# A change to a kernel

A Trainium2 kernel in Tile. Each change is traced through the code before it is run; then its result is given, and at the end why.

## The inputs

From the reference program:

~~~python
kernel_name = 'mk_conv_seq_d2_conv_nchw256_7e3a4a'
~~~

The reference program's inputs, by name, type and shape:

~~~text
x: float32 [2, 256, 64, 64]
L0_conv_mask: float32 [2, 1, 32, 32]
L0_conv_Wq: float32 [256, 256]
L0_conv_bq: float32 [256]
L0_conv_Wk: float32 [256, 256]
L0_conv_bk: float32 [256]
L0_conv_Wv: float32 [256, 256]
L0_conv_bv: float32 [256]
L0_conv_Wf: float32 [256, 512]
L0_conv_bf: float32 [256]
L1_conv_qkv_w: float32 [256, 768]
L1_conv_qkv_b: float32 [768]
L1_conv_out_w: float32 [256, 256]
L1_conv_out_b: float32 [256]
L1_conv_ca_w1: float32 [256, 64]
L1_conv_ca_b1: float32 [64]
L1_conv_ca_w2: float32 [64, 256]
L1_conv_ca_b2: float32 [256]
L1_conv_sa_w1: float32 [64, 4, 7, 7]
L1_conv_sa_b1: float32 [64]
L1_conv_bn1_g: float32 [64]
L1_conv_bn1_b: float32 [64]
L1_conv_bn1_m: float32 [64]
L1_conv_bn1_v: float32 [64]
L1_conv_sa_w2: float32 [256, 1, 7, 7]
L1_conv_sa_b2: float32 [256]
L1_conv_bn2_g: float32 [256]
L1_conv_bn2_b: float32 [256]
L1_conv_bn2_m: float32 [256]
L1_conv_bn2_v: float32 [256]
~~~

## The kernel

This version passes the check below. Parts that the changes do not touch are left out, as marked.

~~~python
import math
from collections import deque
from contextlib import ExitStack
import concourse.bass as bass
import concourse.tile as tile
from concourse import mybir
from concourse.masks import make_identity
from concourse._compat import with_exitstack
F32 = mybir.dt.float32
I32 = mybir.dt.int32
AF = mybir.ActivationFunctionType
ALU = mybir.AluOpType
AX = mybir.AxisListType
PSUM = bass.MemoryType.PSUM
B, C, H, W = 2, 256, 64, 64
N = H * W
P = 128
KC = C // P
CH = 512
NCHUNK = N // CH
HEADS0, HD0 = 8, 32
NPAIR = HEADS0 // 2
HG = 4
NMB = N // P
PB = 4
NPIECE = NMB // PB
AHEAD = 2
EB = 8
DN = 8
EARLY = 9
HEADS1, HD1 = 4, 64
WS = 8
NW = W // WS
CR = 64
KS, PAD = 7, 3
WP = W + 2 * PAD
RB = 30
BLOCKS = ((0, 0, 24), (17, 24, 40), (34, 40, 64))
HALVES = (slice(0, 64), slice(64, 128))
NG = C // 4
UG = 4
UQ = UG // 4
NU = NG // UG
UW = UG * KS
EPS = 1e-5
ROOM = 4 * len(BLOCKS) * UG * WP
SCALE0 = 1.0 / math.sqrt(HD0)
SAFE = 60.0
@with_exitstack
def conv_seq_kernel(ctx: ExitStack, tc: tile.TileContext, a, out):
    nc = tc.nc
    const = ctx.enter_context(tc.tile_pool(name="const", bufs=1))
    dram = ctx.enter_context(tc.tile_pool(name="dram", bufs=1, space=bass.MemoryType.DRAM))
    psum = ctx.enter_context(ExitStack())
    ps = {}
    def psum_layout(name, pairs, ones):
        psum.close()
        for k, n in (("pair", pairs), ("one", ones)):
            ps[k] = psum.enter_context(
                tc.tile_pool(name=f"ps{name}{k}", bufs=n, space=PSUM)
            )
    def psum2(name):
        return ps["pair"].tile([P, 2, CH], F32, tag="s", name=name)
    def psum1(name):
        return ps["one"].tile([P, CH], F32, tag="h", name=name)
    psum_layout("0", 3, 2)
    ident = const.tile([P, P], F32, name="ident")
    make_identity(nc, ident)
    ones = const.tile([P, P], F32, name="ones")
    nc.gpsimd.memset(ones, 1.0)
    headsum = const.tile([P, 32], F32, name="headsum")
# ... lines 72 to 74 left out
    keysum = const.tile([P, HEADS0, 4, HEADS0], F32, name="keysum")
# ... lines 76 to 78 left out
    foldsum = const.tile([P, 3, 4, HEADS0], F32, name="foldsum")
    nc.gpsimd.memset(foldsum, 0.0)
    for h in range(HEADS0):
        n, rows = (0, 32) if h < HG else (1 + (h - HG) // 2, 64)
        p = rows * (h % HG if h < HG else h % 2)
        nc.gpsimd.memset(foldsum[p : p + rows, n, :, h : h + 1], 1.0)
    foldsum = foldsum.rearrange("p n i h -> p n (i h)")
    xo = const.tile([P, KC, WS, WP], F32, name="xo")
    nc.gpsimd.memset(xo, 0.0)
    cbias1 = const.tile([P, NU], F32, name="cbias1")
    q_s = {
        (b, c): dram.tile([P, KC * CH], F32, name=f"qs_{b}_{c}")
        for b in range(B)
        for c in range(NCHUNK)
    }
    inv_s = {
        (b, c): dram.tile([HG, KC, 4, P], F32, name=f"invs_{b}_{c}")
        for b in range(B)
        for c in range(NCHUNK)
    }
    mask_s = dram.tile([B, NCHUNK, CH], F32, name="masks")
    x_s = dram.tile([B, len(BLOCKS), P, NG, WP], F32, name="xs")
    w_s = dram.tile([NU, P, 2 * 32 * UW], F32, name="ws")
    k_s, v_s = (
        {
            (b, g, p): dram.tile([P, PB * P], F32, name=f"{n}s_{b}_{g}_{p}")
# ... lines 105 to 111 left out
    def weight(name, shape, src):
        t = const.tile(shape, F32, name=name)
        pending.append((t, src))
        return t
    wf = weight("WfT", [P, 2 * KC, C], a["WfT"].rearrange("(k p) o -> p k o", p=P))
# ... lines 117 to 124 left out
    cb1 = const.tile([P, 1], F32, name="ca_b1")
    cw2 = const.tile([P, C], F32, name="ca_w2")
    for h in range(2):
        pending.append((cb1[64 * h : 64 * h + 64], a["ca_b1"]))
        pending.append((cw2[64 * h : 64 * h + 64], a["ca_w2"]))
    zero_s = dram.tile([P, 2 * 32 * UW], F32, name="zeros")
    r1_s = dram.tile([32 + 4, NU, UW], F32, name="r1s")
    r2_s = dram.tile([32 + 4, NU, 4, UW // 4], F32, name="r2s")
    def prepare(mk, cwp):
        h2 = H // 2
        m3s, mhs = [], []
        for b in range(B):
            m3 = mk.tile([h2, 3, h2 + 2], F32, tag="m3", name=f"m3_{b}")
# ... lines 138 to 144 left out
            nc.gpsimd.dma_start(m3[h2 - 1 : h2, 2, 1 : h2 + 1], a["mask"][b][h2 - 1 : h2, :])
            m3s.append(m3)
        rows = 32 + 4
        bn1 = cwp.tile([rows, NG, 5], F32, name="bn1")
# ... lines 149 to 151 left out
        raw1 = cwp.tile([rows, NG, KS], F32, name="raw1")
# ... lines 153 to 156 left out
        bj = cwp.tile([P, NU, 5], F32, name="bj")
# ... lines 158 to 160 left out
        bn2 = cwp.tile([rows, 2, 16, 10], F32, name="bn2")
# ... lines 162 to 170 left out
        raw2 = cwp.tile([rows, 16, 4, KS], F32, name="raw2")
# ... lines 172 to 177 left out
        m1 = cwp.tile([rows, NG, KS], F32, name="m1")
        nc.gpsimd.memset(m1, 0.0)
        m2 = cwp.tile([rows, NU, 4, UQ, KS], F32, name="m2")
        nc.gpsimd.memset(m2, 0.0)
        zero = cwp.tile([P, 2 * 32 * UW], F32, name="zero")
# ... lines 183 to 191 left out
        for b, m3 in enumerate(m3s):
            nc.vector.tensor_copy(m3[:, :, 0:1], m3[:, :, 1:2])
            nc.vector.tensor_copy(m3[:, :, h2 + 1 : h2 + 2], m3[:, :, h2 : h2 + 1])
            mid = mk.tile([h2, h2 + 2], F32, tag="mid", name=f"mid_{b}")
            nc.vector.tensor_scalar_mul(mid, m3[:, 1], 0.75)
            mv = mk.tile([h2, 2, h2 + 2], F32, tag="mv", name=f"mv_{b}")
            mh = mk.tile([h2, 2, h2, 2], F32, tag="mh", name=f"mh_{b}")
# ... lines 199 to 202 left out
            m75 = mk.tile([h2, 2, h2], F32, tag="m75", name=f"m75_{b}")
            nc.vector.tensor_scalar_mul(m75, mv[:, :, 1 : h2 + 1], 0.75)
            for o in range(2):
                nc.vector.scalar_tensor_tensor(
                    mh[:, :, :, o], mv[:, :, 2 * o : 2 * o + h2], 0.25, m75, ALU.mult, ALU.add
                )
            for c in range(NCHUNK):
                dst = mask_s[b, c].rearrange("(w r o x) -> o r w x", w=NW, r=4, o=2)
                for o in range(2):
# ... lines 212 to 229 left out
        ):
            g, beta, mean, var, cbias = (t[:, :, i] for i in range(5))
            sc, sh = (cwp.tile(list(g.shape), F32, name=name + i) for i in ("_sc", "_sh"))
            nc.vector.tensor_scalar_add(sc, var, EPS)
            norms.append((g, beta, mean, cbias, sc, sh))
        for n in norms:
            nc.scalar.activation(n[4], n[4], AF.Sqrt)
# ... lines 237 to 243 left out
        (sc1, _), (_, shj), (sc2, sh2) = (n[4:] for n in norms)
# ... lines 245 to 278 left out
    def spread(row, n):
        f = row.shape[-1]
        return row.rearrange("p u f -> u p f").to_broadcast([NU, n, f])
# ... lines 282 to 310 left out
    nm = const.tile([P, B * NCHUNK // 4], F32, name="nm")
    flag = const.tile([1, 1], I32, name="flag")
    warm = const.tile([1, 1], F32, name="warm")
    with (
        tc.tile_pool(name="mk", bufs=2) as mk,
        tc.tile_pool(name="w0", bufs=1) as w0,
        tc.tile_pool(name="st0", bufs=2) as st0,
        tc.tile_pool(name="x0", bufs=1) as x0,
        tc.tile_pool(name="cw", bufs=1) as cwp,
        tc.manual_schedule(),
    ):
        wqk = []
        for n in ("WqT", "WkT", "WvT"):
            t = w0.tile([P, KC, C], F32, name=n)
            nc.scalar.dma_start(t, a[n].rearrange("(k p) o -> p k o", p=P))
            wqk.append(t)
        wq, wk, wv = wqk
        bias = {}
        for n in ("bq", "bk"):
            t = w0.tile([P, KC], F32, name=n)
# ... lines 331 to 333 left out
            bias[n] = t
        chunks = [(b, c) for b in range(B) for c in range(NCHUNK)]
        xs0 = []
        def load_chunk():
            if len(xs0) == len(chunks):
                return
            b, c = chunks[len(xs0)]
            x = x0.tile([P, KC, CH], F32, name=f"x0_{b}_{c}")
            src = a["x"][b].rearrange("(k p) h w -> p k (h w)", p=P)
            nc.sync.dma_start(x, src[:, :, c * CH : (c + 1) * CH])
            xs0.append(x)
        def norms(i, tops):
            s = psum1(f"nrm_{i}")
            for n in range(2 * KC):
                s_ = s[32 * n : 32 * n + 32, 0 : CH // 4]
                nc.tensor.matmul(
                    s_, headsum, tops[:, n].rearrange("p c n -> p (c n)"), start=True, stop=True
                )
            nc.vector.tensor_reduce(nm[:, i : i + 1], s[:, 0 : CH // 4], AX.X, ALU.max)
        prepared = prepare(mk, cwp)
        next(prepared)
        for _ in range(3):
            load_chunk()
        last = None
        for i, (b, c) in enumerate(chunks):
            load_chunk()
            x = xs0[i]
            sq = st0.tile([P, 2 * KC, CH], F32, tag="sq", name=f"sq_{b}_{c}")
            if i % 4 == 0:
                tops = st0.tile([P, 2 * KC, 4, CH // 16], F32, tag="top16", name=f"top16_{i}")
            for n, w in (("q", wq), ("k", wk)):
# ... lines 365 to 377 left out
                t = st0.tile([P, KC, CH], F32, tag=n, name=f"{n}st_{b}_{c}")
                bt = bias["b" + n]
                for g in range(KC):
                    nc.scalar.activation(
                        t[:, g, :], s[:, g, :], AF.Identity, bias=bt[:, g : g + 1]
                    )
                nc.scalar.activation(sq[:, 0:KC] if n == "q" else sq[:, KC:], t, AF.Square)
                if n == "q":
                    nc.sync.dma_start(q_s[b, c], t.rearrange("p g n -> p (g n)"))
                else:
                    for g in range(KC):
                        nc.sync.dma_start(k_s[b, g, c], t[:, g, :])
            nc.vector.tensor_reduce(
                tops[:, :, i % 4], sq.rearrange("p g (n f) -> p g n f", f=16), AX.X, ALU.max
            )
            if i and i % 4 == 0:
                norms(i // 4 - 1, last)
            last = tops
# ... lines 396 to 399 left out
        top = w0.tile([P, 1], F32, name="top")
        for i, (b, c) in enumerate(chunks):
# ... lines 402 to 412 left out
            v = st0.tile([P, KC, 4, P], F32, tag="v", name=f"vst_{b}_{c}")
# ... lines 414 to 422 left out
            elif i == 1:
                nc.tensor.matmul(row[0:1, 0:P], top, ident, start=True, stop=True)
                qk2 = w0.tile([1, 2], F32, name="qk2")
                nc.vector.tensor_reduce(
                    qk2, row[0:1, 0:P].rearrange("p (i r) -> p i r", i=2), AX.X, ALU.max
                )
                prod = w0.tile([1, 1], F32, name="prod")
# ... lines 430 to 444 left out
        for _ in prepared:
            pass
    psum.close()
    def by_columns(out, weights, x, start, stop):
        for o in range(0, weights.shape[-1], 32):
            nc.tensor.matmul(
                out[o : o + 32], weights[:, o : o + 32], x, start=start, stop=stop
            )
    def pipeline(arm, shifted, pools):
        fp, xpool, gp, wp, avp, ctx_conv = pools
        cpool = ctx_conv.enter_context(tc.tile_pool(name=f"conv{arm}", bufs=1))
        ep = ctx_conv.enter_context(tc.tile_pool(name=f"e{arm}", bufs=EB))
        att = ExitStack()
        kvp = att.enter_context(tc.tile_pool(name=f"kv{arm}", bufs=AHEAD + 1))
        qp = att.enter_context(tc.tile_pool(name=f"q{arm}", bufs=2))
        psum_layout(f"att{arm}", 2, 3)
        slots = [
            (b, c, g, m)
            for b in range(B)
            for c in range(NCHUNK)
            for g in range(KC)
            for m in range(NMB)
        ]
        kts, vts, qts, xts, fts, mts, folds = {}, {}, {}, {}, {}, {}, {}
        es, acc, first, totals = {}, {}, {}, {}
        now = [0]
        later = deque()
        stages = deque()
        def at(delay, action):
            later.append((now[0] + delay, action))
        def load_piece(n):
            if n * PB >= len(slots):
                return
            b, c, g, m = slots[n * PB]
            p = m // PB
            nm_ = f"{arm}_{b}_{c}_{g}_{p}"
            k = kvp.tile([P, PB * P], F32, tag="k", name=f"k{nm_}")
            nc.sync.dma_start(k, k_s[b, g, p])
            v = kvp.tile([P, PB, P], F32, tag="v", name=f"v{nm_}")
            nc.sync.dma_start(v, v_s[b, g, p].rearrange("p (m d) -> p m d", m=PB))
            kts[b, c, g, p], vts[b, c, g, p] = k, v
        def load_q(b, c):
            q = qp.tile([P, KC, CH], F32, tag="q", name=f"q{arm}_{b}_{c}")
            nc.sync.dma_start(q, q_s[b, c].rearrange("p (g n) -> p g n", g=KC))
            qts[b, c] = q
        def load_x(b, c):
            x = xpool.tile([P, KC, CH], F32, tag="x", name=f"x{arm}_{b}_{c}")
            src = a["x"][b].rearrange("(k p) h w -> p k (h w)", p=P)
            nc.sync.dma_start(x, src[:, :, c * CH : (c + 1) * CH])
            xts[b, c] = x
            mc = gp.tile([P, CH], F32, tag="mc", name=f"mc{arm}_{b}_{c}")
            nc.sync.dma_start(mc, mask_s[b, c].partition_broadcast(P))
            mts[b, c] = mc
        def row_max(b, c, g):
            q = qts[b, c]
            mx = gp.tile([P, 4, HG, NCHUNK], F32, tag="mx", name=f"mx{arm}_{b}_{c}_{g}")
            for p in range(NPIECE):
                k = kvp.tile([P, PB * P], F32, tag="k", name=f"kx{arm}_{b}_{c}_{g}_{p}")
                nc.sync.dma_start(k, k_s[b, g, p])
                for nb in range(4):
                    for hh in range(2):
                        s = psum2(f"s1{arm}_{b}_{c}_{g}_{nb}_{p}_{hh}")
                        for h in range(2):
                            j = 2 * hh + h
                            r = slice(32 * j, 32 * j + 32)
                            nc.tensor.matmul(
                                s[:, h, :],
                                q[r, g, nb * P : (nb + 1) * P],
                                k[r, :],
                                start=True,
                                stop=True,
                            )
                        nc.vector.tensor_reduce(
                            mx[:, nb, 2 * hh : 2 * hh + 2, p], s, AX.X, ALU.max
                        )
            neg = gp.tile([P, 4, HG], F32, tag="neg", name=f"neg{arm}_{b}_{c}_{g}")
            nc.vector.tensor_reduce(neg, mx, AX.X, ALU.max, negate=True)
            rows = gp.tile([P, CH], F32, tag="rows", name=f"rows{arm}_{b}_{c}_{g}")
            for j in range(HG):
                s = psum2(f"sh{arm}_{b}_{c}_{g}_{j}")
                r = slice(32 * j, 32 * j + 1)
                for nb in range(4):
                    nc.tensor.matmul(
                        s[r, 0, nb * P : (nb + 1) * P],
                        neg[:, nb, j : j + 1],
                        ident,
                        start=True,
                        stop=True,
                    )
                nc.vector.tensor_copy(rows[r, :], s[r, 0, :])
            return rows
        shift = [None]
        def scores(i):
            b, c, g, m = slots[i]
            if shifted and m == 0:
                shift[0] = row_max(b, c, g)
            k, q = kts[b, c, g, m // PB], qts[b, c]
# ... lines 542 to 546 left out
            for j in range(HG):
                r = slice(32 * j, 32 * j + 32)
                for o in HALVES:
                    nc.tensor.matmul(
                        heads[j][o], k[r, cols][:, o], q[r, g, :], start=True, stop=not shifted
                    )
            if shifted:
                for j in range(HG):
                    r = slice(32 * j, 32 * j + 1)
                    for o in HALVES:
                        nc.tensor.matmul(
                            heads[j][o], ones[r, o], shift[0][r, :], start=False, stop=True
                        )
            e = es[i] = ep.tile([P, HG, CH], F32, tag="e", name=f"e{arm}_{i}")
            def exp(tile, h):
                nc.scalar.activation(e[:, h, :], tile, AF.Exp, scale=SCALE0)
            for part in parts[:-1]:
                exp(*part)
            return lambda: exp(*parts[-1])
        def fold(total, b, c, g):
            if g == 0:
                t = cpool.tile([P, 2 * 32 * UW], F32, tag="w0", name=f"fold{arm}_{b}_{c}")
                folds[b, c] = [t[:, n * CH : (n + 1) * CH] for n in range(3)]
            rows = 32 * (g + 1)
            for k in range(P // rows):
                for h in range(HG):
                    dst = folds[b, c][0 if g == 0 else 1 + h // 2]
                    p = rows * (h if g == 0 else h % 2)
                    nc.gpsimd.dma_start(
                        dst[p : p + rows],
                        total[rows * k : rows * k + rows, h, :],
                        accum_op=ALU.add if k else ALU.bypass,
                    )
        def products(i):
            b, c, g, m = slots[i]
            chains = 1 if (b, c) == (B - 1, NCHUNK - 1) else 2
            folded = (b, c) < (B - 1, NCHUNK - 2)
            if m == 0:
                acc[0] = avp.tile([P, CH], F32, tag="av", name=f"av{arm}_{i}")
                acc[1] = ep.tile([P, HG, CH], F32, tag="sum", name=f"sum{arm}_{i}", bufs=3)
                totals[b, c, g] = acc[1]
                if chains == 2:
                    room = cpool.tile([P, ROOM], F32, tag="room", name=f"odd{arm}_{i}")
# ... lines 590 to 595 left out
                nc.tensor.matmul(av[r, :], v[:, m % PB, r], e[:, j, :], start=start, stop=stop)
            e = es.pop(i)
            if m < chains:
                first[m] = e
            else:
                total = acc[1 + m % chains]
                nc.vector.tensor_add(total, first.pop(m % chains, total), e)
            if stop and chains == 2:
                nc.vector.tensor_add(acc[1], acc[1], acc[2])
            if stop:
                if g == 0:
                    fts[b, c] = fp.tile([P, KC, CH], F32, tag="f", name=f"f{arm}_{b}_{c}")
                f = fts[b, c]
                nc.scalar.copy(f[:, g, :], av)
                if folded:
                    fold(totals.pop((b, c, g)), b, c, g)
                if g == 0:
                    return
                both = [] if folded else [totals.pop((b, c, gg)) for gg in range(KC)]
                parts = folds.pop((b, c), [])
                inv = fp.tile([P, P], F32, tag="inv", name=f"inv{arm}_{i}")
                rd = fp.tile([P, KC, 4, P], F32, tag="rd", name=f"rd{arm}_{i}")
                def denominators():
                    s = psum2(f"dn{arm}_{i}")
                    terms = [
                        (keysum[:, h].rearrange("p i h -> p (i h)"), both[h // HG][:, h % HG, :])
                        for h in range(HEADS0 if both else 0)
                    ]
                    terms += [(foldsum[:, n], part) for n, part in enumerate(parts)]
                    for n, (weights, x) in enumerate(terms):
                        for q in range(4):
                            r = slice(32 * q, 32 * q + 32)
                            nc.tensor.matmul(
                                s[r, 0, 0:P],
                                weights,
                                x[:, q * P : (q + 1) * P],
                                start=(n == 0),
                                stop=(n == len(terms) - 1),
                            )
                    nc.scalar.copy(inv, s[:, 0, 0:P])
                def store_inv(engines):
                    for q in range(4):
                        engines[q % len(engines)].dma_start(
                            inv_s[b, c][:, :, q].rearrange("h g n -> g h n"),
                            inv[32 * q : 32 * q + HEADS0],
                        )
                def spread(engines):
                    for h in range(HG):
                        engines[h % len(engines)].dma_start(
                            rd[32 * h : 32 * h + 32].rearrange("p g q n -> p (g q n)"),
                            inv_s[b, c][h].rearrange("g q n -> (g q n)").partition_broadcast(32),
                        )
                late = EB + 1 if (b, c) == (0, 0) else 0
                wait = DN + 2 * folded
                at(wait, denominators)
                at(wait + 1, lambda: nc.vector.reciprocal(inv, inv))
                queues = (nc.gpsimd,)
                if (b, c) == (B - 1, NCHUNK - 1):
                    queues = (nc.sync, nc.gpsimd)
                at(wait + 1, lambda: store_inv(queues))
                at(wait + 1, lambda: spread(queues))
                at(wait + 7 + late, lambda: nc.vector.tensor_mul(f, f, rd.rearrange("p g q n -> p g (q n)")))
        def stage(b, c):
            x, f = xts.pop((b, c)), fts.pop((b, c))
            tag = f"{arm}_{b}_{c}"
            mc = mts.pop((b, c))
            s = psum2(f"hy{tag}")
            t = gp.tile([P, KC, CH], F32, tag="t", name=f"t{tag}")
            x1 = gp.tile([P, KC, CH], F32, tag="x1", name=f"x1{tag}")
            xw = [x[:, kc, :].rearrange("p (r w c) -> p w r c", r=WS, w=NW) for kc in range(KC)]
            for half in range(2):
                for oc in range(KC):
                    for kc in range(KC * half, KC * half + KC):
                        by_columns(
                            s[:, oc, :],
                            wf[:, kc, oc * P : (oc + 1) * P],
                            f[:, kc - KC, :] if half else xw[kc],
                            start=(kc == 0),
                            stop=(kc == 2 * KC - 1),
                        )
            for oc in range(KC):
                nc.scalar.activation(
                    t[:, oc, :], s[:, oc, :], AF.Identity, bias=bf[:, oc : oc + 1]
                )
            for oc in range(KC):
                nc.vector.tensor_mul(t[:, oc, :], t[:, oc, :], mc)
                win = "p (w r c) -> p w r c"
                nc.vector.tensor_add(
                    x1[:, oc, :].rearrange(win, w=NW, r=WS),
                    t[:, oc, :].rearrange(win, w=NW, r=WS),
                    xw[oc],
                )
            nxt = (b, c + 1) if c + 1 < NCHUNK else (b + 1, 0)
            if nxt[0] < B:
                load_x(*nxt)
            yield True
            half = CH // 2
            toks = [slice(half * h, half * h + half) for h in range(2)]
            s = psum2(f"ca1{tag}")
            for kc in range(KC):
                for h in range(2):
                    by_columns(
                        s[64 * h : 64 * h + 64, 0, 0:half],
                        cw1[:, kc, :],
                        x1[:, kc, toks[h]],
                        start=(kc == 0),
                        stop=(kc == KC - 1),
                    )
            gt = gp.tile([P, half], F32, tag="g", name=f"g{tag}")
            nc.scalar.activation(gt, s[:, 0, 0:half], AF.Relu, bias=cb1)
            yield
            s = psum2(f"ca2{tag}")
            for oc in range(KC):
                for h in range(2):
                    r = slice(64 * h, 64 * h + 64)
                    nc.tensor.matmul(
                        s[:, h, half * oc : half * oc + half],
                        cw2[r, oc * P : (oc + 1) * P],
                        gt[r, :],
                        start=True,
                        stop=True,
                    )
            t = gp.tile([P, KC, CH], F32, tag="t", name=f"sg{tag}")
            for oc in range(KC):
                nc.scalar.activation(
                    t[:, oc, :].rearrange("p (h n) -> p h n", h=2),
                    s[:, :, half * oc : half * oc + half],
                    AF.Tanh,
                    bias=cb2[:, oc : oc + 1],
                    scale=0.5,
                )
            u = wp.tile([P, KC, CH], F32, tag="u", name=f"u{tag}")
            nc.vector.scalar_tensor_tensor(u, t, 1.0, x1, ALU.add, ALU.mult)
            yield True
            qks, es_, mxs, sums = [], [], [], []
            def project(hc):
                s = psum2(f"qk{tag}_{hc}")
                for j in range(2):
                    o = (KC * j + hc) * P
                    for kc in range(KC):
                        by_columns(
                            s[:, j, :],
                            wqkv[:, kc, o : o + P],
                            u[:, kc, :],
                            start=(kc == 0),
                            stop=(kc == KC - 1),
                        )
                return s
            def project_out(hc, s):
                qk = wp.tile([P, 2, CH], F32, tag=f"qk{hc}", name=f"qk{tag}_{hc}")
                for j in range(2):
                    n = KC * j + hc
                    nc.scalar.activation(
                        qk[:, j, :],
                        s[:, j, :],
                        AF.Identity,
                        bias=bqkv[:, n : n + 1],
                        scale=0.5 * HD1**-0.5 if j == 0 else 0.5,
                    )
                qks.append(qk)
            def window_scores(hc):
                qk = qks[hc]
                s = psum2(f"sc{tag}_{hc}")
                for t in range(4):
                    for w in range(2):
                        for h in range(2):
                            r = slice(64 * h, 64 * h + 64)
                            p = 64 * ((w + t) % 2)
                            tok = slice(t * P + 64 * w, t * P + 64 * w + 64)
                            nc.tensor.matmul(
                                s[p : p + 64, h, 64 * t : 64 * t + 64],
                                qk[r, 0, tok],
                                qk[r, 1, tok],
                                start=True,
                                stop=True,
                            )
                e = wp.tile([P, 8, 64], F32, tag=f"ew{hc}", name=f"ew{tag}_{hc}")
                nc.scalar.copy(
                    e.rearrange("p (h n) k -> p h (n k)", h=2), s[:, :, 0 : 4 * 64]
                )
                mx = gp.tile([P, 8], F32, tag=f"mxw{hc}", name=f"mxw{tag}_{hc}")
                nc.vector.tensor_reduce(mx, e, AX.X, ALU.max, negate=True)
                es_.append(e)
                mxs.append(mx)
            def window_exp(hc):
                e, mx = es_[hc], mxs[hc]
                rs = gp.tile([P, 8], F32, tag=f"rsw{hc}", name=f"rsw{tag}_{hc}")
                for n in range(8):
                    nc.scalar.activation(
                        e[:, n, :],
                        e[:, n, :],
                        AF.Exp,
                        bias=mx[:, n : n + 1],
                        accum_out=rs[:, n : n + 1],
                    )
                sums.append(rs)
            def normalise(hc):
                e, rs = es_[hc], sums[hc]
                nc.vector.reciprocal(rs, rs)
                nc.vector.tensor_mul(e, e, rs.unsqueeze(2).to_broadcast([P, 8, 64]))
            project_out(0, project(0))
            yield True
            window_scores(0)
            yield
            s = project(1)
            window_exp(0)
            project_out(1, s)
            yield True
            window_scores(1)
            normalise(0)
            yield
            v = wp.tile([P, 4, C], F32, tag="vw", name=f"vw{tag}")
            s = psum2(f"vw{tag}")
            sv = s.rearrange("p a (t o) -> p (a t) o", t=2)
            for t in range(4):
                for kc in range(KC):
                    by_columns(
                        sv[:, t, :],
                        u[:, kc, t * P : (t + 1) * P],
                        wqkv[:, kc, 2 * C : 3 * C],
                        start=(kc == 0),
# ... lines 817 to 819 left out
            nc.scalar.copy(v, sv)
            yield True
            normalise(1)
            yield
            s = psum2(f"pt{tag}")
            st = s.rearrange("p a (t c h q) -> p a t c h q", t=2, c=KC, h=2)
            for hc in range(KC):
                for h in range(2):
                    for tt in range(2):
                        for odd in range(2):
                            for w in range(2):
                                r = slice(64 * w, 64 * w + 64)
                                p = 64 * ((w + odd) % 2)
                                nc.tensor.matmul(
                                    st[r, odd, tt, hc, h, :],
                                    es_[hc][p : p + 64, 4 * h + 2 * tt + odd, :],
                                    ident[p : p + 64, p : p + 64],
                                    start=True,
                                    stop=True,
                                )
            pt = wp.tile([P, 2, 2, KC, 2, 64], F32, tag="pt", name=f"pt{tag}")
            nc.scalar.copy(pt, st)
            yield True
            s = psum2(f"o{tag}")
            o = s.rearrange("p w (a t q) -> p w a t q", a=KC, t=4)
            for hc in range(2):
                for t in range(4):
                    for w in range(2):
                        for h in range(2):
                            n = 2 * hc + h
                            r = slice(64 * w, 64 * w + 64)
                            nc.tensor.matmul(
                                o[64 * h : 64 * h + 64, w, hc, t, :],
                                v[r, t, n * HD1 : (n + 1) * HD1],
                                pt[r, t % 2, t // 2, hc, h, :],
                                start=True,
                                stop=True,
                            )
            ots = []
            for kc in range(KC):
                ot = wp.tile([P, CH], F32, tag=f"ew{kc}", name=f"ot{tag}_{kc}")
                ots.append(ot)
                nc.scalar.activation(
                    ot.rearrange("p (t w q) -> p w t q", t=4, w=2),
# ... lines 864 to 866 left out
                )
            yield True
            s = psum2(f"op{tag}")
            y = gp.tile([P, KC, CH], F32, tag="t", name=f"y{tag}")
# ... lines 871 to 882 left out
            for oc in range(KC):
# ... lines 884 to 888 left out
                for n, (x0, _, _) in enumerate(BLOCKS):
# ... lines 890 to 892 left out
                    for h in range(2):
                        q = 2 * oc + h
                        p = 32 * q + 1 - x0
                        eng = nc.sync if h == 1 and (b, c) == (B - 1, NCHUNK - 1) else nc.gpsimd
                        eng.dma_start(
                            x_s[b, n, p + r0 : p + r1].rearrange("r g w -> g r w"),
                            xo[64 * h : 64 * h + 64, oc, r0 - WS * c : r1 - WS * c, :],
                        )
        items = [(u, (0,)) for u in range(EARLY)] + [(u, (1,)) for u in range(2, EARLY)]
        items += [(u, (0, 1)) for u in range(EARLY, NU - 1)]
        items += [(NU - 1, (0,)), (NU - 1, (1,)), (1, (1,)), (0, (1,))]
        staged, held = [], deque()
        def convolve():
            nb = len(BLOCKS)
            early, xcs, ycs = [], [], []
            room = cpool.tile([P, ROOM], F32, tag="room", name=f"xe{arm}")
            room = room.rearrange("p (k n g w) -> p k n g w", k=4, n=nb, g=UG)
            for k in range(4):
                early.append(room[:, k])
            for k in range(2):
                t = cpool.tile([P, B * nb, WP], F32, name=f"yc{arm}{k}")
                nc.gpsimd.memset(t, 0.0)
                ycs.append(t)
            xs, ws, ys = {}, {}, {}
            weights = deque([*range(1, NU), 1])
            dst = out.rearrange("b (g i) r w -> b i r g w", i=4)
            def load_w(u):
                if u >= NU:
                    return
                n = 2 * 32 * UW
                if u == 0:
                    t = cpool.tile([P, n], F32, tag="w0", name=f"w{arm}{u}")
                else:
                    t = ep.tile([P, HG, CH], F32, tag="e", name=f"w{arm}{u}")
                    t = t.rearrange("p h n -> p (h n)")[:, 0:n]
                nc.sync.dma_start(t, w_s[u])
                ws[u] = t
            def load_x(k):
                u, images = items[k]
                x = xs[k] = early[k % 4] if k < EARLY else xcs[(k - EARLY) % len(xcs)]
                for i, b in enumerate(images):
                    nc.sync.dma_start(
                        x[:, nb * i : nb * i + nb].rearrange("p n g w -> p n (g w)"),
                        x_s[b, :, :, UG * u : UG * u + UG, :].rearrange("n p g w -> p n (g w)"),
                    )
            def load_rows(k):
                while len(xs) < min(k + 1, len(items)) and (
                    staged or B - 1 not in items[len(xs)][1]
                ):
                    load_x(len(xs))
# ... lines 943 to 950 left out
                    for j in range(4):
                        nc.tensor.matmul(
                            s[32 * j : 32 * j + 32, 0 : n * W],
                            w[:, j, d, :],
                            xs[k][:, 0:n, j, d : d + W],
                            start=(d == 0),
                            stop=(d == KS - 1),
                        )
                y = ys[k] = ycs[k % 2]
                nc.scalar.activation(
                    y[:, 0:n, PAD : PAD + W],
                    s[:, 0 : n * W].rearrange("p (n x) -> p n x", x=W),
                    AF.Relu,
                    bias=cbias1[:, u : u + 1],
                )
            def conv2(k):
                u, images = items[k]
                n = nb * len(images)
                y = ys.pop(k)
                w = ws[u][:, 32 * UW :].rearrange("p (m d) -> p d m", d=KS)
                tiles = [psum2(f"c2{arm}{k}_{hh}") for hh in range(2)]
                for d in range(KS):
                    for j in range(4):
                        r = slice(32 * j, 32 * j + 32)
                        for o in HALVES:
                            nc.tensor.matmul(
                                tiles[j // 2][o, j % 2, 0 : n * W],
                                w[r, d, o],
                                y[r, 0:n, d : d + W],
                                start=(d == 0),
                                stop=(d == KS - 1),
                            )
                zs = []
                for m in range(len(images)):
                    z = pool.tile([P, 4, nb * W], F32, tag="z", name=f"z{arm}{k}_{m}", bufs=4)
                    for hh in range(2):
                        nc.scalar.activation(
                            z[:, 2 * hh : 2 * hh + 2, :],
                            tiles[hh][:, :, m * nb * W : (m + 1) * nb * W],
                            AF.Tanh,
                            scale=0.5,
                        )
                    nc.scalar.activation(z, z, AF.Copy, bias=0.25, scale=0.25)
                    zs.append(z.rearrange("p j (n x) -> p j n x", x=W))
                while held:
                    held.popleft()()
                return zs
            def gate(k, zs):
                u, images = items[k]
                for m in range(len(images)):
                    x = xs[k][:, nb * m : nb * m + nb, :, PAD : PAD + W]
                    nc.vector.tensor_mul(zs[m], zs[m], x.rearrange("p n g x -> p g n x"))
            def store(k, zs):
                u, images = items[k]
                engines = (nc.gpsimd, nc.gpsimd, nc.sync)
                if k == len(items) - 1:
                    engines = (nc.scalar, nc.sync)
                elif k == len(items) - 2:
                    engines = (nc.scalar, nc.sync, nc.sync)
                elif k == len(items) - 3:
                    engines = (nc.gpsimd, nc.sync, nc.sync)
                elif len(images) == 2:
                    engines = (nc.gpsimd, nc.sync)
                stores = 0
                for m, b in enumerate(images):
                    for n, (x0, r0, r1) in enumerate(BLOCKS):
                        for i in range(4):
                            p = 32 * i + 1 - x0
                            stores += 1
                            args = (
                                dst[b, i, r0:r1, UG * u : UG * u + UG, :],
                                zs[m][p + r0 : p + r1, :, n, :],
                            )
                            eng = engines[stores % len(engines)]
                            if eng is nc.scalar:
                                held.append(lambda a=args: nc.scalar.dma_start(*a))
                            else:
                                eng.dma_start(*args)
                if k == len(items) - 1:
                    while held:
                        held.popleft()()
            def more():
                if staged and not xcs:
                    for n in range(3):
                        t = ep.tile([P, HG, CH], F32, tag="sum", name=f"xl{arm}{n}", bufs=3)
                        t = t.rearrange("p h n -> p (h n)")[:, 0 : B * nb * UG * WP]
                        xcs.append(t.rearrange("p (n g w) -> p n g w", n=B * nb, g=UG, w=WP))
                    xcs.append(pool.tile([P, B * nb, UG, WP], F32, name=f"xl{arm}3"))
                    for n in (2, 0):
                        xcs.append(room[:, n : n + 2].rearrange("p k n g w -> p (k n) g w"))
                    load_rows(EARLY)
                return bool(xcs)
            load_rows(3)
            load_w(0)
            pool = yield
            for _ in range(4):
                load_w(weights.popleft())
            conv1(0)
            yield
            for k, (u, images) in enumerate(items):
                while len(xs) <= k + 1 < len(items):
                    if not more():
                        yield
                conv1(k + 1)
                yield
                more()
                z = conv2(k)
                yield
                more()
                gate(k, z)
                if xcs:
                    load_rows(min(len(xs) + (k >= EARLY - 1), k + len(xcs)))
                elif k + 4 < EARLY:
                    load_rows(k + 4)
                store(k, z)
                if weights and (weights[0] <= 1 + EB or k >= EARLY + 4):
                    load_w(weights.popleft())
        def run_later():
            for _ in range(len(later)):
                due, action = later.popleft()
                if due <= now[0]:
                    action()
                else:
                    later.append((due, action))
        def run_stages():
            while stages:
                waits = next(stages[0], stages)
                if waits is not stages:
                    return waits
                stages.popleft()
        banded = bands()
        nc.scalar.activation(warm, ones[0:1, 0:1], AF.Exp)
        load_q(0, 0)
        for n in range(AHEAD):
            load_piece(n)
        load_x(0, 0)
        for i in range(2):
            scores(i)()
        for i, (b, c, g, m) in enumerate(slots):
            now[0] = i
            if (b, c, g, m) == (B - 1, NCHUNK - 1, 0, 12):
                for _ in banded:
                    pass
                conv = convolve()
                next(conv)
            if m % PB == 0:
                load_piece(i // PB + AHEAD)
            if g == KC - 1 and m == 0:
                nxt = (b, c + 1) if c + 1 < NCHUNK else (b + 1, 0)
                if nxt[0] < B:
                    load_q(*nxt)
            rest = scores(i + 2) if i + 2 < len(slots) else None
            products(i)
            if rest:
                rest()
            if g == KC - 1 and m == NMB - 1:
                late = EB + 4 if (b, c) == (0, 0) else 0
                at(DN + 8 + ((b, c) < (B - 1, NCHUNK - 2)) + late, lambda b=b, c=c: stages.append(stage(b, c)))
            run_later()
            if i % 5 == 1:
                next(banded, None)
            if i % 4 == 0:
                run_stages()
        psum.close()
        att.close()
        psum_layout(f"conv{arm}", 3, 1)
        conv.send(att.enter_context(tc.tile_pool(name=f"late{arm}", bufs=1)))
        next(conv)
        while later:
            now[0] += 1
            run_later()
            if len(slots) + DN <= now[0] <= len(slots) + DN + 2:
                next(conv)
        while stages:
            if run_stages():
                next(conv)
        staged.append(True)
        for _ in conv:
            pass
        psum.close()
        att.close()
    def arm(name, shifted):
        with (
            tc.tile_pool(name=f"f{name}", bufs=1) as fp,
            tc.tile_pool(name=f"x{name}", bufs=1) as xpool,
            tc.tile_pool(name=f"g{name}", bufs=1) as gp,
            tc.tile_pool(name=f"w{name}", bufs=1) as wp,
            tc.tile_pool(name=f"av{name}", bufs=1, space=PSUM) as avp,
            ExitStack() as ctx_conv,
            tc.manual_schedule(),
        ):
            pipeline(name, shifted, (fp, xpool, gp, wp, avp, ctx_conv))
    safe = nc.values_load(flag[0:1, 0:1], min_val=0, max_val=1)
    with tc.If(safe > 0) as cond:
        arm("a", False)
    with cond.Else():
        arm("b", True)
def _layout(inputs):
    import numpy as np
    t = {k: np.asarray(v) for k, v in inputs.items()}
    l0 = {k[len("L0_conv_") :]: v for k, v in t.items() if k.startswith("L0_conv_")}
    l1 = {k[len("L1_conv_") :]: v for k, v in t.items() if k.startswith("L1_conv_")}
    def cols(v):
        return v.reshape(-1, P).T
    def pairs(v):
        return v.reshape(NPAIR, 2, HD0).transpose(1, 2, 0)
    def shuffled(v):
        v = v.reshape((CR, 2, 2) + v.shape[1:])
        return np.moveaxis(v, (2, 0, 1), (0, 1, 2)).reshape((P, 2) + v.shape[3:])
    bn1 = np.stack([l1[n] for n in ("bn1_g", "bn1_b", "bn1_m", "bn1_v", "sa_b1")], 1)
    bn2 = np.stack([shuffled(l1[n]) for n in ("bn2_g", "bn2_b", "bn2_m", "bn2_v", "sa_b2")], 1)
    arrays = {
        "x": t["x"],
        "mask": l0["mask"][:, 0],
        "WqT": l0["Wq"].T,
        "WkT": l0["Wk"].T,
        "WvT": l0["Wv"].T,
        "WfT": l0["Wf"].T,
        "bq": pairs(l0["bq"]),
        "bk": pairs(l0["bk"]),
        "bv": cols(l0["bv"]),
        "bf": cols(l0["bf"]),
        "qkv_w": l1["qkv_w"],
        "qkv_b": cols(l1["qkv_b"]),
        "out_w": l1["out_w"],
        "out_b": cols(l1["out_b"]),
        "ca_w1": l1["ca_w1"],
        "ca_b1": l1["ca_b1"][:, None],
        "ca_w2": l1["ca_w2"],
        "ca_b2": cols(l1["ca_b2"]),
        "sa_w1": shuffled(l1["sa_w1"].reshape(C, KS * KS)),
        "sa_w2": shuffled(l1["sa_w2"].reshape(C, KS * KS)),
        "bn1": bn1[:, :, None],
        "bn2": bn2,
    }
    return {k: np.ascontiguousarray(v) for k, v in arrays.items()}
def kernel(**inputs):
    import concourse.bacc as bacc
    from concourse.bass_utils import run_bass_kernel_spmd
    arrays = _layout(inputs)
    nc = bacc.Bacc("TRN2", target_bir_lowering=False, num_devices=1)
    aps = {
        k: nc.dram_tensor(f"in_{k}_dram", v.shape, mybir.dt.from_np(v.dtype), kind="ExternalInput").ap()
        for k, v in arrays.items()
    }
    out = nc.dram_tensor("out_0_dram", (B, C, H, W), F32, kind="ExternalOutput").ap()
    with tile.TileContext(nc) as tc:
        conv_seq_kernel(tc, aps, out)
    r = run_bass_kernel_spmd(nc, [{f"in_{k}_dram": v for k, v in arrays.items()}], core_ids=[0])
    return r.results[0]["out_0_dram"]
~~~

## The check

Each version is built for the chip and then run in the instruction-level simulator with its race detector on. The run must end, and the outputs must be finite and agree with the reference within bounds. A version can fail by a data race, a semaphore race, a deadlock, NaN or inf, wrong values, a read of memory that it has not written, or a refusal by the build. The simulator fills memory that was never written with NaN and refuses most reads of bytes that still belong to an earlier tile. Tile gives a tile its slot at its first write; tiles of one tag take their slots in the order in which the code first writes them, while other ready work may be reordered; a deadlock over slots is found when the kernel is built.

## Change 1, to the kernel above

~~~diff
--- before.py
+++ after.py
@@ -703,7 +703,7 @@
                     )
             gt = gp.tile([P, half], F32, tag="g", name=f"g{tag}")
             nc.scalar.activation(gt, s[:, 0, 0:half], AF.Relu, bias=cb1)
-            yield
+            yield True
             s = psum2(f"ca2{tag}")
             for oc in range(KC):
                 for h in range(2):
@@ -1058,13 +1058,19 @@
                 yield
                 more()
                 gate(k, z)
+                if k == 0:
+                    first = z
+                    continue
                 if xcs:
                     load_rows(min(len(xs) + (k >= EARLY - 1), k + len(xcs)))
                 elif k + 4 < EARLY:
                     load_rows(k + 4)
+                if k == 1:
+                    store(0, first)
                 store(k, z)
-                if weights and (weights[0] <= 1 + EB or k >= EARLY + 4):
-                    load_w(weights.popleft())
+                for _ in range(1 + (k <= 2)):
+                    if weights and (weights[0] <= 1 + EB or k >= EARLY + 4):
+                        load_w(weights.popleft())
         def run_later():
             for _ in range(len(later)):
                 due, action = later.popleft()
@@ -1104,8 +1110,10 @@
             if rest:
                 rest()
             if g == KC - 1 and m == NMB - 1:
-                late = EB + 4 if (b, c) == (0, 0) else 0
-                at(DN + 8 + ((b, c) < (B - 1, NCHUNK - 2)) + late, lambda b=b, c=c: stages.append(stage(b, c)))
+                late = 5 if (b, c) < (B - 1, NCHUNK - 2) else 0
+                if (b, c) == (0, 0):
+                    late = EB + 5
+                at(DN + 8 + late, lambda b=b, c=c: stages.append(stage(b, c)))
             run_later()
             if i % 5 == 1:
                 next(banded, None)
~~~

### Trace

1. The diff, hunk by hunk.
- Hunk 1: the yield after the `gt` Relu in `stage` becomes `yield True`. It touches the return value of `run_stages` and the count of `next(conv)` calls in `while stages:`.
- Hunk 2a: at k == 0 `convolve` keeps `first = z` and skips `load_rows`, `store` and `load_w`. `store(0, first)` moves to k == 1. It touches tag "z" (bufs=4), `xs`, `early` (tag "room") and `out`.
- Hunk 2b: the weight load may run twice at k = 1, 2. It touches tag "e" (EB = 8 slots), `weights` and `ws`.
- Hunk 3: the extra delay goes from 1 to 5 for folded chunks other than (0, 0). It touches the time at which `stage` is queued, and so `f`, `x`, `mc`.

2. Hunk 3, timing of the stage against the normalise.
- Folded chunk: `wait = 10`, the mul on `f` is traced at +17. The stage was queued at +17 and is now queued at +21.
- Chunk (0,0): mul at 10+7+9 = 26. Stage before 16+1+12 = 29, now 16+13 = 29.
- Last two chunks: +16, unchanged.
The mul still precedes the stage's first read of `f`.

3. Is the single slot of tag "f" released in time? With i0 the last slot of a chunk, i0 ≡ 63 mod 64. `run_stages` runs at i % 4 == 0, so the first segment runs at i0+21 (before: i0+17). That segment holds all the stage's reads of `f` and of `x`. The next chunk first writes its `f` at i0+32, in `nc.scalar.copy(f[:, g, :], av)`. For (0,0) the segment runs at i0+29. Both are below 32, so the question closes.

4. Does the stage finish inside its window? In the main loop each call runs one segment whatever is yielded. `stage` has 12 yields, so 13 calls, ending at i0+21+48 = i0+69. The next stage begins at i0+85, or at i0+81 for chunk (1,6). No overlap. Chunk (1,6) starts at i0+17 and ends at i0+65, past the main loop's last call at i0+61. This is unchanged, and its last segment runs in `while stages:`.

5. Hunk 1 and the count of conv steps. The yields of `conv` are numbered Y0 (`pool = yield`), Y1 (after `conv1(0)`), then two per item, a and b. `send` reaches Y1, and the following `next` reaches k0a. `while later:` gives three calls: k0b, then gate(0) with k1a, then k1b. In `while stages:` the first call finishes stage (1,6), pops it, and runs the first segment of (1,7), which yields True. True yields of `stage`, before: after hy, ca2, project 0, project 1, vw, pt, o = 7. Now 8. Eight calls from k1b reach k2a, k2b, k3a, k3b, k4a, k4b, k5a, k5b. Before, `staged` was set at k5a. Now it is set at k5b.

6. The count of `xs` on the passing code. `load_rows(3)` gives len 4. At each k with `k + 4 < EARLY`, `load_rows(k + 4)` gives len k+5, up to 9 at k = 4. `more()` does nothing until `staged`.

7. The count on the new code. k = 0 skips the load, so len stays 4. The guard at k = 1 asks 4 <= 2, which is false. At k = 1 `load_rows(5)` loads items 4 and 5, len 6. Item 4 goes to `early[0]`, last read by gate(0). Item 5 goes to `early[1]`, last read by gate(1), traced just above. k = 2, 3, 4 give len 7, 8, 9. The ring of four is respected so far.

8. The `xcs` phase, new. Resuming from k5b, `more()` builds six buffers: three of tag "sum", `xl3`, `room[2:4]`, `room[0:2]`. `load_rows(9)` loads item 9 into xcs[0], len 10. Items 9 to 15 are single-image, `(u, (1,))`. The per-item bound is min(len + (k >= 8), k + 6), and `load_rows(n)` fills to n+1.
- k = 5: min(10, 11) = 10, item 10 into xcs[1], len 11.
- k = 6: min(11, 12), item 11 into xcs[2], len 12.
- k = 7: min(12, 13), item 12 into xcs[3], len 13.
- k = 8: min(14, 14), items 13 and 14, len 15, after `gate(8)`.
Item 13 goes to xcs[4] = early 2 and 3, last held by items 6 and 7, both gated. Item 14 goes to xcs[5] = early 0 and 1, held by item 8, gated just before. Was the old sequence different? There `more()` fired on resuming from k5a, len 10, and k = 5 gave the same min(10, 11). The loads are identical, with item 9's load one segment later. No buffer is overwritten early.

9. Tag "z", four slots. z0 now lives until `store(0, first)` at k = 1. z1 is written in conv2(1), so two are live. `first` is a name of `convolve`, bound before its read at k = 1, and `pipeline`'s `first` dict is not read in `convolve`, so the shadowing is harmless. `store(0, ...)` uses gpsimd and sync and reads SBUF, which is legal. Its rows of `out` belong to u = 0, b = 0 and are written once.

10. The weights, tag "e". `weights` = 1..15, 1 (NU = 16). Four loads after the send take w1..w4. The condition is `weights[0] <= 9` or k >= 13.
- Old: k = 0..4 load w5..w9.
- New: k = 0 none, k = 1 loads w5, w6, k = 2 loads w7, w8, k = 3 loads w9, k = 4 stops at 10.
The set is the same, with w9 one item earlier. Each arrives before use: w5 is needed by conv1(5) at k = 4.

11. Slots for w9. w1..w8 fill eight slots. w9 needs w1's slot. The last printed read of the first w1 is conv2(1), since u = 1 returns only after the reload rebinding `ws[1]`. w9 at k = 3 is traced after conv2(1), so there is no cycle. w2..w9 stay until items 9 to 16. At k = 13 w10 loads, with w2..w6 done. That part is unchanged. The attention `e` tiles were all read in the main loop, before these loads. The head of conv1 is left out, and its use of `ws` is not guessed at.

12. PSUM interleave. The new `next(conv)` falls after ca1's Relu, the last reader of that "s" tile. The pool has three pairs and conv2 takes two. At each True yield every stage PSUM tile has its reader traced: `s = project(1)` is consumed before its yield. conv1 and conv2 drain their own tiles within a segment, so no slot wait points backward.

13. Does conv read `x_s` rows not yet written? Before `staged`, `load_rows` loads only items without image 1. Image 0 was staged long before. The tag "sum" tiles are taken after `denominators` has read `both`. The order "room" then `xe` is unchanged.

14. Weighing. No read precedes its writer and no slot cycle appears. The riskiest new accesses are the double load into `early[0]` and `early[1]` at k = 1, closed by `gate(k, z)` standing above it, and the later stage against the single "f" slot, closed by i0+21 < i0+32. The forecast is a pass, with residual risk in the lines of conv1 and bands that are left out.

Verdict before the run: it passes the check (chance of passing: 88 in 100).

### Result

The version passed the check.

## Why change 1 passed

A near version deadlocked:

~~~text
DeadlockException: Deadlock detected!
Tile fa_0_1_3298 (needed by I-3299, InstTensorCopy from kernel.py::609) is waiting for a slot of tag 'f' of pool 'fa' (bufs=1); all of that tag's slots are held by fa_0_0_1881.
Tile xa_0_1_3388 (needed by I-3389, InstDMACopy from kernel.py::493) is waiting for a slot of tag 'x' of pool 'xa' (bufs=1); all of that tag's slots are held by xa_0_0_1168.
Tile ava_96_3338 (needed by I-3341, InstMatmult from kernel.py::596) is waiting for a slot of tag 'av' of pool 'ava' (bufs=1); all of that tag's slots are held by ava_64_2613.
If the tiles on a line above must be live at the same time, raise bufs= for their tag or give some of them another tag.
[cut]
~~~

From that version to this one:

~~~diff
--- before.py
+++ after.py
@@ -1111,6 +1111,8 @@
                 rest()
             if g == KC - 1 and m == NMB - 1:
-                late = EB + 4 if (b, c) == (0, 0) else 0
-                at(DN + 8 + 5 * ((b, c) < (B - 1, NCHUNK - 2)) + late, lambda b=b, c=c: stages.append(stage(b, c)))
+                late = 5 if (b, c) < (B - 1, NCHUNK - 2) else 0
+                if (b, c) == (0, 0):
+                    late = EB + 5
+                at(DN + 8 + late, lambda b=b, c=c: stages.append(stage(b, c)))
             run_later()
             if i % 5 == 1:
~~~

The easiest break was the single slot of tag 'f'. The stage's first segment holds the reads of `f` and `x`, and in the main loop `run_stages()` runs only at `i % 4 == 0`. The next chunk first writes its `f` at i0+32, a trip on which `run_stages()` does not run (95 % 4 = 3), so the last call before that write is at i0+29. Under `tc.manual_schedule()` the segment must therefore be traced before that write. This rule comes from the code and the message.

The near version added both delays for chunk (0,0): DN + 8 + 5 + EB + 4 = 33, so its stage was queued at 63+33 = 96. The write of `fa_0_1` comes at 95, while `fa_0_0` still has untraced readers; this is the message's first line. `xa_0_1` waits because `xa_0_0` is read in that segment. `ava_96` likely waits because the blocked copy is the last reader of `ava_64`.

Here `late = EB + 5` replaces the 5 rather than adding to it: 16+13 = 29, trip 92, a multiple of 4, three trips before 95. The passing kernel had the same 29 (16+1+12). Other folded chunks run at i0+21. Tile found that deadlock while building, so no program existed. The pass settles nothing about the chip (not run).

The trace in hindsight. The forecast was right. Step 3 decided it: segments at i0+21 and, for (0,0), i0+29, both below the write of `f` at i0+32. The near version's 33 is the case that comparison excludes. The final weighing names 21 as the margin, while the tightest one is (0,0) at 29, which step 3 did close. Step 4 counts 12 yields where the printed code of `stage` shows 11: the twelfth stands in the left-out lines, so the 13 calls end at i0+69, and chunk (1,6) ends in `while stages:` as steps 4 and 5 say. The conclusions of both steps, no overlap and eight `next(conv)` calls, stand. Step 11 rested on the left-out head of conv1 for the reads of `ws`, and step 12 on it for conv1's PSUM tile; both are settled for the simulator by the pass.

To carry over. When the delay of a stage that frees a `bufs=1` tile is changed under a manual schedule, add up all delay terms for each special-cased chunk, round up to the trip on which stages run, and compare with the trip of the next first write to that tag.
